# A change to a kernel

A Trainium2 kernel in raw Bass. Each change is traced through the code before it is run; then its result is given, and at the end why.

## The inputs

From the reference program:

~~~python
kernel_name = 'mk_gps_d1_gnn_r8_7e26f8'
~~~

The reference program's inputs, by name, type and shape:

~~~text
x: float32 [6250, 256]
src: int32 [206250]
dst: int32 [206250]
L0_gnn_W: float32 [256, 256]
L0_gnn_attn_l: float32 [1, 8, 32]
L0_gnn_attn_r: float32 [1, 8, 32]
L0_gnn_bias: float32 [256]
L0_mix_W_qkv: float32 [256, 768]
L0_mix_b_qkv: float32 [768]
L0_mix_W_out: float32 [256, 256]
L0_mix_b_out: float32 [256]
L0_ffn_Wr: float32 [256, 8]
L0_ffn_br: float32 [8]
L0_ffn_W1: float32 [8, 256, 512]
L0_ffn_b1: float32 [8, 512]
L0_ffn_W2: float32 [8, 512, 256]
L0_ffn_b2: float32 [8, 256]
L0_ffn_gamma: float32 [256]
L0_ffn_beta: float32 [256]
~~~

## The kernel

This version passes the check below. Parts that the changes do not touch are left out, as marked.

~~~python
import math
from contextlib import ExitStack
import concourse.bass as bass
from concourse import mybir
F32 = mybir.dt.float32
BF16 = mybir.dt.bfloat16
I32 = mybir.dt.int32
ALU = mybir.AluOpType
ACT = mybir.ActivationFunctionType
AX = mybir.AxisListType
RMAX = bass.bass_isa.ReduceOp.max
P = 128
N = 6250
C = 256
H = 8
HC = C // H
KC = C // P
NT = -(-N // P)
LAST = N - (NT - 1) * P
E = 206250
G = 2
EG = G * P
U = -(-E // EG)
STEPS = U + NT - 1
# ... lines 25 to 30 stand in the diff
KCH = -(-(NB * SB + SB) // P)
KS = KCH * P
UCH = -(-U // P)
NONE = 16384
TW = C + H
PARTS = 3
AW = 2 * H
NE = 8
# ... lines 39 to 53 left out
FG = 3
HB = [2, 3, 7, 2, 3, 7, 2, 3]
HB_BEFORE = [-1, 0, -2] + [f - 2 for f in range(3, len(HB))]
NG = NT // FG
A2_LAST = NT - 1
# ... lines 59 to 64 stand in the diff
    eng.wait_ge(sem, count)
class Chain:
    def __init__(self, eng, sem, base=0):
        self.eng, self.sem, self.n = eng, sem, base
    def __call__(self, ins):
        ins.then_inc(self.sem, 1)
        self.n = self.n + 1
        self.eng.wait_ge(self.sem, self.n)
def build(nc, x, src, dst, W, attn_l, attn_r, gnn_bias, W_qkv, b_qkv, W_out, b_out,
          Wr, br, W1, b1, W2, b2, gamma, beta, out):
# ... lines 75 to 78 left out
    with ExitStack() as ctx:
        def sb(name, shape, dt=F32):
            return ctx.enter_context(nc.sbuf_tensor(name, shape, dt))
        def sem(name):
            return ctx.enter_context(nc.semaphore(name))
        def sems(name, n):
            return [sem(f"{name}{i}") for i in range(n)]
        bank = [ctx.enter_context(nc.psum_tensor(f"bank{i}", [P, 512], F32)) for i in range(8)]
        X = sb("X", [P, NT, C])
        acc = sb("acc", [P, NT * TW])
        WORK = R3 * TB * (TW + P + P // 2)
# ... lines 90 to 94 left out
        srcT = cols[:, 0:KS * G].bitcast(I32)
        dstT = cols[:, KS * G:2 * KS * G]
# ... lines 97 to 100 left out
        ident = sb("ident", [P, P])
        iota_p = sb("iota_p", [P, P])
        ones = sb("ones", [P, P])
        wg = sb("wg", [P, KC, C + 2 * H])
        wqkv = sb("wqkv", [P, KC, 3 * C])
        kx = sb("kx", [P, KC, C + 2])
        wout = kx[:, :, 0:C]
        wvo = sb("wvo", [P, KC, C])
        kvw = sb("kvw", [P, KC, C])
        bqk = sb("bqk", [1, 2, C])
        rows = sb("rows", [1, 3, C])
        bv_col = sb("bv_col", [P, KC])
        bvo = sb("bvo", [P, C])
        bvx = kvw[:, 0, :].rearrange("p (k n) -> p k n", k=KC)
        stat = sb("stat", [P, NT, 6])
        sc = sb("sc", [P, 4, NT])
        nq = sb("nq", [P, NT])
        mean = sb("mean", [P, NT])
        rstd = sb("rstd", [P, NT])
# ... lines 120 to 131 left out
        wr_sb = sb("wr_sb", [P, KC, NE])
        mcol = sb("mcol", [P, KC])
        route = sb("route", [1, 16, NE])
# ... lines 135 to 153 left out
        def view(n):
            nonlocal o
            o += n
            return work[:, o - n:o]
        prod = view(KC * C).rearrange("p (k n) -> p k n", k=KC)
        attn = view(2 * C).rearrange("p (a n) -> p a n", a=2)
        wvT = view(KC * C).rearrange("p (k n) -> p k n", k=KC)
# ... lines 161 to 163 left out
        uio = view(UCH)
        fcol = view(UCH)
        ucol = view(KCH)
        tcol = view(KCH)
        lastd = view(UCH).bitcast(I32)
        lastt = view(UCH).bitcast(I32)
        ucol_i = view(KCH).bitcast(I32)
        iotai = cmp.bitcast(I32)
        urow = view(2 * KS).rearrange("p (a n) -> p a n", a=2)
        f_src = view(KCH * EG).rearrange("p (c e) -> p c e", e=EG)
# ... lines 174 to 185 stand in the diff
        b1_sb = view(TOP * FC).rearrange("p (e f) -> p e f", e=TOP)
        x2s = [view(FG * C).rearrange("p (t c) -> p t c", t=FG) for _ in range(2)]
        x2t = [view(KC * FG * P).rearrange("p (k n) -> p k n", k=KC) for _ in range(2)]
        hT = [a.rearrange("p (f n) -> p f n", f=TOP * FC)
              for a in (view(TOP * FC * FG * P), cols[:, 0:TOP * FC * FG * P])]
        y = [wqkv[:].rearrange("p k n -> p (k n)")[:, i * FG * C:(i + 1) * FG * C].rearrange("p (t c) -> p t c", t=FG)
             for i in range(2)]
        gb = view(2 * C).rearrange("p (a c) -> p a c", a=2)
        ystat = view(2 * FG * 6).rearrange("p (a t s) -> p a t s", a=2, s=6)
        ysc = view(2 * 6 * FG).rearrange("p (a s t) -> p a s t", a=2, s=6)
        assert o <= WORK, (o, WORK)
        def acc_tile(t):
            return acc[:, t * TW:(t + 1) * TW]
        var_ready = sem("var_ready")
# ... lines 200 to 205 stand in the diff
        acc_zero = sem("acc_zero")
        dve_own = sem("dve_own")
        lastd_loaded = sem("lastd_loaded")
        lastd_clear = sem("lastd_clear")
        cmp_done = sem("cmp_done")
        u_counted = sem("u_counted")
        t_ready = sem("t_ready")
        ucol_ready = sem("ucol_ready")
        steps_gathered = sem("steps_gathered")
        f_ready = sem("f_ready")
        steps_turned = sem("steps_turned")
        steps_kept = sem("steps_kept")
        wg_ready = sem("wg_ready")
        wqk_ready = sem("wqk_ready")
        wvt_turned = sem("wvt_turned")
        wvt_kept = sem("wvt_kept")
        wvo_made = sem("wvo_made")
        wvo_kept = sem("wvo_kept")
        bvx_ready = sem("bvx_ready")
        crow_ready = sem("crow_ready")
# ... lines 226 to 230 left out
        a_kept = sem("a_kept")
        xx_stored = sems("xx_stored", A4)
        h_stored = sems("h_stored", A4)
# ... lines 234 to 300 left out
        y_ready = sem("y_ready")
        out_stored = sems("out_stored", 2)
        block = ctx.enter_context(nc.Block())
# ... lines 304 to 310 stand in the diff
                    batch(i, q, side, first)
            three(0, "qk")
            with eng.Fori(1, A2_LAST) as i:
                three(i, "qk")
            three(A2_LAST, "qk")
            yield
            three(B_FIRST, "mix", True)
            with eng.Fori(B_FIRST + 1, B_LAST) as i:
                three(i, "mix")
            three(B_LAST, "mix_end")
# ... lines 321 to 335 stand in the diff
        @block.sync
        def _(sp):
            sp.wait_ge(lastd_clear, 1)
            for c in range(UCH):
                n = min(P, U - c * P)
                sp.dma_start(lastd[0:n, c:c + 1], dst[c * P:c * P + n, EG - 1:EG],
                             allow_slow_non_contiguous=True).then_inc(lastd_loaded, 16)
            for c in range(6):
                sp.dma_start(X[:, c * XC:(c + 1) * XC, :], xv[:, c * XC:(c + 1) * XC, :]).then_inc(x_loaded[c], 16)
            sp.wait_ge(dve_own, 1)
            sp.dma_start(X[0:LAST, NT - 1, :], x[(NT - 1) * P:N, :]).then_inc(x_loaded[6], 16)
            def tile(t, p, n):
                sp.wait_ge(xnt_kept, t + 1)
# ... lines 349 to 355 stand in the diff
                sp.dma_start(q2t_d[bass.ds(t, 1)].rearrange("o p c -> p (o c)"),
                             q2t_c[:].rearrange("p k n -> p (k n)")).then_inc(q2t_stored, 16)
            def batch(i, q, side, first):
                if side == "qk" and q == 0:
                    wait(sp, qk_made, i)
                    sp.dma_start(xnt_c[:].rearrange("p k n -> p (k n)"),
                                 xnt_d[bass.ds(i, 1)].rearrange("o p c -> p (o c)")).then_inc(xnt_loaded, 16)
                    wait(sp, kx_added, i)
                    sp.dma_start(xn_c[:, 0:C], xn_d[bass.ds(i, 1)].rearrange("o p c -> p (o c)")).then_inc(xn_loaded, 16)
                    if not (isinstance(i, int) and i == 0):
                        store_q2t(i - 1)
                if side == "mix" or (side == "mix_end" and q == 0):
                    t = (i - B_FIRST) * R3 + q
                    if first and q == 0:
                        sp.wait_ge(q2t_stored, 16 * NT)
                        sp.wait_ge(q2_turned, NT)
                    wait(sp, mix_made, t - R3 + 1)
                    sp.dma_start(mix_in[q][0], xnt_d[bass.ds(t, 1)].rearrange("o p c -> p (o c)")).then_inc(mix_loaded[q], 16)
                    sp.dma_start(mix_in[q][1], q2t_d[bass.ds(t, 1)].rearrange("o p c -> p (o c)")).then_inc(mix_loaded[q], 16)
            for _ in phases(sp, batch):
                store_q2t(NT - 1)
            sp.wait_ge(route_ready, 1)
            sp.dma_start(gb[:, 0, :], gamma.unsqueeze(0).to_broadcast([P, C])).then_inc(e_loaded, 16)
            sp.dma_start(gb[:, 1, :], beta.unsqueeze(0).to_broadcast([P, C])).then_inc(e_loaded, 16)
            for e in range(TOP):
                n = sp.value_load(route_i[0:1, e:e + 1], min_val=0, max_val=NE - 1)
                sp.dma_start(w1_sb[:, e], W1[bass.ds(n, 1)].rearrange("o (k p) f -> p (o k) f", p=P)).then_inc(e_loaded, 16)
                sp.dma_start(w2_sb[:, e], W2[bass.ds(n, 1)].rearrange("o (f p) d -> p (o f) d", p=P)).then_inc(e_loaded, 16)
                sp.dma_start(b1_sb[:, e, :], b1[bass.ds(n, 1)].rearrange("o (f p) -> p (o f)", p=P),
                             allow_slow_non_contiguous=True).then_inc(e_loaded, 16)
                sp.dma_start(b2r[:, e, :], b2[bass.ds(n, 1)]).then_inc(e_loaded, 16)
            def store(g, p):
                sp.wait_ge(y_ready, g + 1)
                if isinstance(g, int) and g == NG:
                    sp.dma_start(out[g * FG * P:N, :], y[p][0:LAST, 0, :]).then_inc(out_stored[p], 16)
# ... lines 391 to 396 left out
            store(NG, 0)
            sp.wait_ge(out_stored[0], 16 * (NG // 2 + 1))
            sp.wait_ge(out_stored[1], 16 * (NG // 2))
        @block.gpsimd
        def _(pool):
            nc.gpsimd.memset(ident[:], 0.0).then_inc(id_set, 1)
            nc.gpsimd.memset(ones[:], 1.0).then_inc(id_set, 1)
            pool.wait_ge(id_set, 1)
            nc.gpsimd.affine_select(out=ident[:], in_=ident[:], compare_op=ALU.not_equal, fill=1.0, base=0,
                                    pattern=[[-1, P]], channel_multiplier=1).then_inc(id_set, 1)
# ... lines 407 to 413 stand in the diff
                    nc.gpsimd.indirect_dma_start(
                        out=g[:, c, :], out_offset=None, in_=table,
                        in_offset=bass.IndirectOffsetOnAxis(ap=ucol_i[:, c:c + 1], axis=0)).then_inc(steps_gathered, 16)
            pool.wait_ge(ext_ready, 1)
            nc.gpsimd.partition_all_reduce(amax[:, 1, :], amax[:, 0, :], P, RMAX).then_inc(ext_all, 1)
            for stored in (h_stored, xx_stored):
                all_stored(pool, stored)
            pool.wait_ge(wvo_kept, 1)
            def batch(i, q, side, first):
                b = i * R3 + q
                pool.wait_ge(idx_ready, b + 1)
                wait(pool, summed, SB * (b - R3 + 1))
                pool.sem_inc(batch_begun, 1)
                for j in range(TB):
                    nc.gpsimd.indirect_dma_start(
                        out=ring[q][:, j, :], out_offset=None, in_=h_tab,
                        in_offset=bass.IndirectOffsetOnAxis(ap=idx[:, q, j:j + 1], axis=0)).then_inc(gathered[q], 16)
# ... lines 431 to 435 left out
            def seg_gathers():
                with pool.Fori(0, NB * TB) as j:
                    pool.wait_ge(seg_hot, j + 1)
                    nc.gpsimd.tensor_copy(seg_i[:], srcT[:, bass.ds(j, 1)]).then_inc(seg_idx, 1)
                    pool.wait_ge(seg_idx, j + 1)
                    pool.sem_inc(seg_begun, 1)
                    nc.gpsimd.indirect_dma_start(
                        out=seg_rows, out_offset=None, in_=h_tab,
                        in_offset=bass.IndirectOffsetOnAxis(ap=seg_i[:, 0:1], axis=0)).then_inc(seg_in, 16)
# ... lines 445 to 447 left out
            def stage(g, p, n):
                wait(pool, x2_turned, g - 1)
                a3 = acc[:].rearrange("p (t w) -> p t w", w=TW)
                nc.gpsimd.tensor_copy(x2s[p][:, 0:n, :], a3[:, bass.ds(g * FG, n), 0:C]).then_inc(x2_staged, 1)
# ... lines 452 to 455 left out
            with pool.Fori(1, NG // 2) as i:
                stage(i * 2, 0, FG)
                stage(i * 2 + 1, 1, FG)
# ... lines 459 to 491 stand in the diff
                wait(act, xx_stored[p], n * 16)
                nc.scalar.copy(xnt_a[p].rearrange("p k n -> p (k n)"), bank[p % 2][:, 0:C]).then_inc(xnt_kept, 1)
            def tile(t, p, n):
                if not (isinstance(t, int) and t == NT - 1):
                    turned_xn(t + 1, (p + 1) % A4, n + (p + 1) // A4)
                act.wait_ge(h_made, t + 1)
                wait(act, h_stored[p], n * 16)
# ... lines 499 to 505 stand in the diff
                wait(act, a2c_picked, b - R3 + 1)
                for k in range(2):
                    act.wait_ge(hot_turned, b * 2 + k + 1)
                    nc.scalar.copy(hotT[q][:, k * 4:k * 4 + 4, :].rearrange("p j d -> p (j d)"),
                                   bank[k][:]).then_inc(hotT_kept, 1)
            def weights(b, q):
                act.wait_ge(u_ready, b + 1)
                nc.scalar.activation(ring[q][:, :, C:TW], zb[:, q, 0, :].rearrange("p (j h) -> p j h", h=H),
# ... lines 514 to 519 stand in the diff
            def batch(i, q, side, first):
                b = i * R3 + q
                last = isinstance(i, int) and i == IT
                if not last:
# ... lines 524 to 527 left out
                if side == "qk":
                    if q == 1:
                        act.wait_ge(qk_made, i + 1)
                        wait(act, q2_turned, i)
                        nc.scalar.activation(q2[:], bank[5][:, 0:C], ACT.Square, accum_out=qs[:, 0:1]).then_inc(q2_squared, 1)
                        nc.scalar.activation(k2[:], bank[5][:, C:2 * C], ACT.Square, accum_out=qs[:, 1:2]).then_inc(q2_squared, 1)
                    if q == 2:
                        act.wait_ge(k2_ready, i + 1)
                        nc.scalar.activation(sq[:], q2[:], ACT.Square, accum_out=nq[:, bass.ds(i, 1)]).then_inc(k2_squared, 1)
# ... lines 537 to 540 left out
            def keep_q2t(t):
                act.wait_ge(q2_turned, t + 1)
                wait(act, q2t_stored, 16 * t)
                nc.scalar.copy(q2t_c[:].rearrange("p k n -> p (k n)"), bank[5][:, 0:C]).then_inc(q2t_kept, 1)
            for _ in phases(act, batch):
                keep_q2t(NT - 1)
                act.wait_ge(kx_turned, 1)
                nc.scalar.copy(wqkv[:].rearrange("p k n -> p (k n)")[:, 0:2 * C], bank[5][:]).then_inc(kxt_kept, 1)
                act.wait_ge(k2_squared, 2 * NT)
                nc.scalar.activation(nq[:], nq[:], ACT.Sqrt).then_inc(roots, 1)
# ... lines 551 to 557 stand in the diff
                                         scale=rstd[:, t:t + 1]).then_inc(x2_ready, 1)
            act.wait_ge(mean_made, 1)
            nc.scalar.copy(sq[0:1, :], bank[0][0:1, 0:C]).then_inc(mean_kept, 1)
            act.wait_ge(mean_made, 2)
            nc.scalar.copy(mcol[:], bank[1][:, 16:16 + KC]).then_inc(mean_kept, 1)
            act.wait_ge(soft_in, 1)
            nc.scalar.activation(route[:, 2, :], route[:, 1, :], ACT.Exp).then_inc(soft_out, 1)
            act.wait_ge(soft_in, 2)
            nc.scalar.activation(route[:, 6, :], route[:, 5, :], ACT.Exp).then_inc(soft_out, 1)
            act.wait_ge(soft_in, 3)
            nc.scalar.activation(route[:, 12, 0:1], route[:, 11, 0:1], ACT.Exp).then_inc(soft_out, 1)
            def x2_out(g, p, n):
                act.wait_ge(x2_turned, g + 1)
                for k in range(KC):
                    nc.scalar.copy(x2t[p][:, k, 0:n * P], bank[k][:, 0:n * P]).then_inc(x2t_kept, 1)
# ... lines 573 to 579 stand in the diff
            x2_out(0, 0, FG)
            act.wait_ge(e_loaded, 16 * NX)
            hidden(0, 0, FG, False)
            x2_out(1, 1, FG)
            hidden(1, 1, FG, False)
            with act.Fori(1, NG // 2) as i:
                for p in range(2):
                    x2_out(i * 2 + p, p, FG)
# ... lines 588 to 595 stand in the diff
            turn = nc.tensor.transpose
            pe.wait_ge(id_set, 3)
            pe.wait_ge(cmp_done, 1)
            for c in range(KCH):
                mm(bank[6][:, c:c + 1], cmp[:, c * P:(c + 1) * P], ones[:, 0:1], start=True, stop=True)
            for k in range(2):
# ... lines 602 to 632 stand in the diff
                for k in range(KC):
                    ins = turn(bank[p % 2][:, k * P:(k + 1) * P], xn_a[p][:, k * P:(k + 1) * P], ident[:])
                ins.then_inc(xn_turned, 1)
            def tile(t, p, n):
                if not (isinstance(t, int) and t == NT - 1):
                    xn_in(t + 1, (p + 1) % A4)
                pe.wait_ge(xnt_kept, t + 1)
                wait(pe, h_kept, t - 1)
                for k in range(KC):
# ... lines 642 to 648 stand in the diff
                    wait(pe, hotT_kept, b * 2 + k - 1)
                    for j in range(4):
                        ins = turn(bank[k][:, j * P:(j + 1) * P], hot[q][:, k * 4 + j, :], ident[:])
                    ins.then_inc(hot_turned, 1)
            def pick(b, q):
                _, ts = nc.values_load_multi_w_load_instructions(
                    t_a2c[0:1, bass.ds(b * SB, SB)], engines=[mybir.EngineType.PE], min_val=0,
                    max_val=(NT - 1) * PARTS * AW, skip_runtime_bounds_check_because="steps' node tiles are clamped")
                pe.wait_ge(hotT_kept, b * 2 + 2)
                wait(pe, u_ready, b)
# ... lines 659 to 663 left out
            pe.wait_ge(t_ready, 1)
            pe.wait_ge(a_kept, NT)
            pe.wait_ge(h_kept, NT)
            pe.wait_ge(steps_kept, 2 * KCH)
# ... lines 668 to 682 left out
            def batch(i, q, side, first):
# ... lines 684 to 687 left out
                for s in range(SB):
# ... lines 689 to 692 left out
                    wait(pe, added, b * SB + s - 1)
# ... lines 694 to 697 left out
                if side == "qk":
                    if q == 0:
                        pe.wait_ge(xnt_loaded, (i + 1) * 16)
                        wait(pe, q2t_kept, i)
# ... lines 702 to 720 left out
                if side == "mix" or (side == "mix_end" and q == 0):
                    t = (i - B_FIRST) * R3 + q
                    if first and q == 0:
                        pe.wait_ge(kvw_ready, 1)
                        pe.wait_ge(crow_ready, 1)
                    pe.wait_ge(mix_loaded[q], (i - B_FIRST + 1) * 32)
                    xt, q2t = (a.rearrange("p (k n) -> p k n", k=KC) for a in mix_in[q])
                    wait(pe, mix_added, t * 2)
# ... lines 729 to 748 left out
            def x2_in(g, p, n):
                pe.wait_ge(x2_staged, g + 1)
                wait(pe, x2t_kept, g * KC)
# ... lines 752 to 774 left out
            mm(bank[4][:, 0:TOP], ones[0:1, :], route[0:1, 14, 0:TOP], start=True, stop=True).then_inc(wsel_made, 1)
            pe.wait_ge(b2_ready, 1)
            mm(bank[6][:, 0:C], ones[0:1, :], b2r[0:1, 2, :], start=True, stop=True).then_inc(b2_made, 1)
            def hidden(g, p, n):
                pe.wait_ge(x2t_kept, (g + 1) * KC)
                for f in range(TOP * FC):
                    before = HB_BEFORE[f]
                    wait(pe, hid_kept, g * (TOP * FC) + before)
# ... lines 783 to 786 left out
            def down(g, p, n):
                pe.wait_ge(hid_kept, (g + 1) * (TOP * FC))
                for j in range(n):
                    wait(pe, y_added, g * FG + j - FG + 1)
# ... lines 791 to 814 left out
        def _(dve):
            v = nc.vector
            own = Chain(dve, dve_own)
            def ln_stats(link, n, st, s, m, r):
                v.tensor_tensor(s[1], st[:, :, 2], st[:, :, 5], ALU.add).then_inc(link.sem, 1)
                v.tensor_tensor(s[2], st[:, :, 1], st[:, :, 4], ALU.add).then_inc(link.sem, 1)
                link.n = link.n + 2
                link(v.tensor_tensor(s[0], st[:, :, 1], st[:, :, 4], ALU.subtract))
                link(v.scalar_tensor_tensor(out=s[0], in0=s[0], scalar=C / 4.0, in1=s[0], op0=ALU.mult, op1=ALU.mult))
                v.tensor_scalar(m, s[2], 0.5, None, ALU.mult).then_inc(link.sem, 1)
                link.n = link.n + 1
                link(v.tensor_tensor(s[1], s[1], s[0], ALU.add))
                v.tensor_scalar(r, s[1], 1.0 / C, LN_EPS, ALU.mult, ALU.add).then_inc(var_ready, 1)
                dve.wait_ge(root_ready, n + 1)
                link(v.reciprocal(r, r))
# ... lines 830 to 847 left out
            dve.sem_inc(cmp_done, 1)
            def measure(c):
                dve.wait_ge(x_loaded[c], 16)
                for t in range(c * XC, min((c + 1) * XC, NT)):
                    v.bn_stats(stat[:, t, :], X[:, t, :]).then_inc(x_measured, 1)
            measure(0)
            dve.wait_ge(u_counted, 1)
            v.tensor_scalar(ucol, bank[6][:, 0:KCH], float(U), None, ALU.min).then_inc(dve_own, 1)
# ... lines 856 to 859 left out
            own(v.tensor_tensor(tcol, kcol, bank[6][:, 0:KCH], ALU.subtract))
            own(v.tensor_scalar(tcol, tcol, float(NT - 1), float(P), ALU.min, ALU.mult))
            own(v.tensor_tensor(urow[0:1, 1, :], kio[0:1, :], urow[0:1, 0, :], ALU.subtract))
            own(v.tensor_scalar(urow[0:1, 1, :], urow[0:1, 1, :], float(NT - 1), None, ALU.min))
            v.tensor_scalar(t_acc[:], urow[0:1, 1, :], float(TW), None, ALU.mult).then_inc(dve_own, 1)
            own.n += 1
# ... lines 866 to 872 stand in the diff
                    ins.then_inc(dve_own, 1)
                    own.n += 1
                dve.wait_ge(dve_own, own.n)
                for k in range(KC):
                    ins = v.tensor_reduce(wg[:, k, C + a * H:C + (a + 1) * H], prod[:, k, :].rearrange("p (h j) -> p h j", h=H),
# ... lines 878 to 916 stand in the diff
            v.tensor_reduce(amax[:, 0, 0:H], a1t[:].rearrange("p t h -> p h t"), AX.X, ALU.max).then_inc(dve_own, 1)
            own.n += 1
            own(v.tensor_reduce(amax[:, 2, 0:H], a1t[:].rearrange("p t h -> p h t"), AX.X, ALU.min))
            own(v.tensor_scalar(amax[:, 0, H:2 * H], amax[:, 2, 0:H], -1.0, None, ALU.mult))
            dve.sem_inc(ext_ready, 1)
# ... lines 922 to 924 left out
            own(v.tensor_tensor(small[:, 0:H], amax[:, 1, 0:H], amax[:, 1, H:2 * H], ALU.add))
            v.tensor_copy(cz, amax[:, 1, 0:H].unsqueeze(1).to_broadcast([P, NT, H])).then_inc(dve_own, 1)
            own.n += 1
            own(v.tensor_reduce(small[:, H:H + 1], small[:, 0:H], AX.X, ALU.max))
            own(v.tensor_scalar(flag[:], small[0:1, H:H + 1], SPREAD, None, ALU.is_gt))
            dve.sem_inc(flag_ready, 1)
            wide = dve.value_load(flag[0:1, 0:1], min_val=0, max_val=1)
            with dve.If(wide > 0):
# ... lines 933 to 939 stand in the diff
                dve.sem_inc(seg_hot, 1)
                with dve.Fori(0, NB * SB) as k:
                    t = dve.value_load(t_acc[0:1, bass.ds(k, 1)], min_val=0, max_val=(NT - 1) * TW)
                    for g in range(G):
                        j = k * G + g
                        link = Chain(dve, seg_own, j * 5 + 1)
                        link(v.tensor_scalar(seg_onehot, iota_p[:], dstT[:, bass.ds(j, 1)], None, ALU.is_equal))
                        dve.wait_ge(seg_in, (j + 1) * 16)
                        v.tensor_tensor(seg_diag, ident[:].unsqueeze(1).to_broadcast([P, H, P]),
                                        seg_rows[:, C:TW].unsqueeze(2).to_broadcast([P, H, P]), ALU.mult).then_inc(seg_hot, 1)
# ... lines 950 to 958 left out
                link = Chain(dve, seg_own, NB * TB * 5 + 1)
# ... lines 960 to 969 left out
            dve.sem_inc(c_ready, 1)
            w4 = wqkv[:, :, 0:2 * C].rearrange("p k (a n) -> p k a n", a=2)
            own(v.tensor_reduce(small[:, 0:4].rearrange("p (k a) -> p k a", a=2), w4, AX.X, ALU.add))
            v.tensor_reduce(small[0:1, 4:6], bqk[:], AX.X, ALU.add).then_inc(dve_own, 1)
# ... lines 974 to 976 left out
            for k in range(KC):
                for a in range(2):
                    own(v.tensor_scalar(w4[:, k, a, :], w4[:, k, a, :], small[:, 8 + 2 * k + a:9 + 2 * k + a], None, ALU.add))
            for a in range(2):
                own(v.tensor_scalar(bqk[:, a, :], bqk[:, a, :], small[0:1, 12 + a:13 + a], None, ALU.add))
            own(v.memset(xn_c[:, C:C + 1], 1.0))
            dve.sem_inc(wqk_ready, 1)
            def one_hots(b, q):
                wait(dve, summed, (b - R3 + 1) * SB)
                v.tensor_tensor(hot[q], iota_p[:].unsqueeze(1).to_broadcast([P, TB, P]),
                                dstT[:, bass.ds(b * TB, TB)].unsqueeze(2).to_broadcast([P, TB, P]),
# ... lines 988 to 994 stand in the diff
                z = [zb[:, q, k, :].rearrange("p (j h) -> p j h", h=H) for k in range(3)]
                pk = bank[2][:, 0:TB * AW].rearrange("p (j a) -> p j a", a=AW)
                link = Chain(dve, z_own, b * 3)
                link(v.tensor_tensor(z[0], ring[q][:, :, C:TW], pk[:, :, 0:H], ALU.add))
                link(v.scalar_tensor_tensor(out=z[1], in0=z[0], scalar=SLOPE, in1=z[0], op0=ALU.mult, op1=ALU.max))
                link(v.tensor_tensor(z[2], z[1], pk[:, :, H:AW], ALU.subtract))
# ... lines 1001 to 1004 left out
            def batch(i, q, side, first):
                b = i * R3 + q
                last = isinstance(i, int) and i == IT
                _, ts = nc.values_load_multi_w_load_instructions(
# ... lines 1009 to 1015 left out
                def add(s):
                    dve.wait_ge(summed, b * SB + s + 1)
                    wait(dve, added, b * SB + s)
                    a = acc[:, bass.ds(ts[s], TW)]
                    v.tensor_tensor(a, bank[3 + s % 2][:, 0:TW], a, ALU.add).then_inc(added, 1)
                if side == "mix" or (side == "mix_end" and q < 2):
                    t = (i - B_FIRST) * R3 + q - 1
                    if not (first and q == 0):
                        dve.wait_ge(mix_made, t + 1)
                        xt = X[:, bass.ds(t, 1), :]
                        v.tensor_tensor(xt, xt, bank[5][:, 0:C].unsqueeze(1), ALU.add).then_inc(mix_added, 1)
                        dve.wait_ge(mix_added, t * 2 + 1)
                        v.scalar_tensor_tensor(out=xt, in0=bank[6][:, 0:C].unsqueeze(1), scalar=nq[:, bass.ds(t, 1)],
                                               in1=xt, op0=ALU.mult, op1=ALU.add).then_inc(mix_added, 1)
# ... lines 1030 to 1044 left out
            for _ in phases(dve, batch):
# ... lines 1046 to 1049 left out
                dve.sem_inc(kx_kept, 1)
# ... lines 1051 to 1062 left out
                dve.sem_inc(kvw_ready, 1)
# ... lines 1064 to 1069 left out
            for c in range(NXP + 2):
                if c < NXP:
                    m = a3[:, c * XP:(c + 1) * XP, 0:C].rearrange("p t (h c) -> p t h c", h=H)
                    r_ = a1t[:, c * XP:(c + 1) * XP, :].unsqueeze(3).to_broadcast([P, XP, H, HC])
                    v.tensor_tensor(m, m, r_, ALU.mult).then_inc(msg_scaled, 1)
                if 0 < c <= NXP:
                    dve.wait_ge(msg_scaled, c)
                    xc = X[:, (c - 1) * XP:c * XP, :]
                    v.tensor_tensor(xc, xc, a3[:, (c - 1) * XP:c * XP, 0:C], ALU.add).then_inc(x1_made, 1)
                if c > 1:
                    dve.wait_ge(x1_made, c - 1)
                    for t in range((c - 2) * XP, (c - 1) * XP):
                        ins = v.bn_stats(stat[:, t, :], X[:, t, :])
# ... lines 1083 to 1089 stand in the diff
            for t in range(XD, NT):
                v.tensor_scalar(acc_tile(t)[:, 0:C], X[:, t, :], mean[:, t:t + 1], rstd[:, t:t + 1],
                                ALU.subtract, ALU.mult).then_inc(x2_late, 1)
            def r(n, w=NE):
                return route[0:1, n, 0:w]
            io = iota_p[0:1, 0:NE]
            dve.wait_ge(logits_made, 1)
            own(v.scalar_tensor_tensor(out=r(1), in0=bank[1][0:1, 0:NE], scalar=1.0 / N, in1=r(0), op0=ALU.mult, op1=ALU.add))
            own(v.tensor_reduce(r(3, 1), r(1), AX.X, ALU.max))
            own(v.tensor_scalar(r(1), r(1), r(3, 1), None, ALU.subtract))
            dve.sem_inc(soft_in, 1)
# ... lines 1101 to 1110 left out
            dve.sem_inc(soft_in, 1)
# ... lines 1112 to 1124 left out
            dve.sem_inc(soft_in, 1)
# ... lines 1126 to 1130 left out
            dve.sem_inc(route_ready, 1)
# ... lines 1132 to 1137 left out
            dve.sem_inc(b2_ready, 1)
# ... lines 1139 to 1143 left out
            dve.sem_inc(w2_scaled, 1)
            def finish(g, p, n):
                link = Chain(dve, y_own, g * (n_links))
                base = link.n
                wait(dve, out_stored[p], 16 * ((g - p) // 2))
                for j in range(n):
                    dve.wait_ge(y_made, g * FG + j + 1)
                    v.tensor_tensor(y[p][:, j, :], bank[4 + j][:, 0:C],
                                    acc[:, bass.ds((g * FG + j) * TW, C)], ALU.add).then_inc(y_added, 1)
                dve.wait_ge(y_added, g * FG + n)
                yy = y[p][:, 0:n, :]
                def wide(a):
                    return a.unsqueeze(1).to_broadcast([P, n, C])
                link(v.tensor_tensor(yy, yy, wide(b2w), ALU.add))
# ... lines 1158 to 1164 stand in the diff
                link(ins)
                link(v.tensor_tensor(yy, yy, wide(gb[:, 0, :]), ALU.mult))
                link(v.tensor_tensor(yy, yy, wide(gb[:, 1, :]), ALU.add))
                v.tensor_tensor(yy, yy, X[:, bass.ds(g * FG, n), :], ALU.add).then_inc(y_ready, 1)
# ... lines 1169 to 1171 left out
            with dve.Fori(1, NG // 2) as i:
# ... lines 1173 to 1178 left out
def kernel(**inputs):
# ... lines 1180 to 1184 left out
    for name in _IN:
        a = np.ascontiguousarray(inputs[name])
        if name in ('src', 'dst'):
            rows = np.full(((U + 1) * EG,), 0 if name == 'src' else NONE, a.dtype)
# ... lines 1189 to 1196 left out
~~~

## The check

Each version is built for the chip and then run in the instruction-level simulator with its race detector on. The run must end, and the outputs must be finite and agree with the reference within bounds. A version can fail by a data race, a semaphore race, a deadlock, NaN or inf, wrong values, a read of memory that it has not written, or a refusal by the build. The simulator fills memory that was never written with NaN and refuses most reads of bytes that still belong to an earlier tile.

## Change 1, to the kernel above

~~~diff
--- before.py
+++ after.py
@@ -25,6 +25,7 @@
 SB = 4
 TB = SB * G
 NB = -(-STEPS // SB)
+Q_MID = 4
 A4 = 4
 R3 = 3
 IT = NB // R3
@@ -59,6 +60,7 @@
 B_FIRST = A2_LAST + 1
 B_LAST = B_FIRST + (NT - 1) // R3
 assert NB == IT * R3 + 1 and NT == FG * NG + 1 and (NT - 1) % R3 == 0 and (NT - 1) % A4 == 0 and B_LAST < IT
+assert NT == 3 * A4 * Q_MID + 1
 def wait(eng, sem, count):
     if isinstance(count, int) and count <= 0:
         return
@@ -174,12 +176,17 @@
         f_dst = view(KCH * EG).rearrange("p (c e) -> p c e", e=EG)
         g_src, g_dst = (f.bitcast(I32) for f in (f_src, f_dst))
         assert o <= WORK, (o, WORK)
-        o -= 2 * KCH * EG
-        xx_a = [view(2 * C) for _ in range(A4)]
+        A_COLS = A4 * (2 * C + C + 2 * H)
+        o = 0
+        def early(n):
+            nonlocal o
+            o += n
+            return acc[:, o - n:o]
+        xx_a = [early(2 * C) for _ in range(A4)]
         xn_a = [a[:, 0:C] for a in xx_a]
         xnt_a = [a[:, C:2 * C].rearrange("p (k n) -> p k n", k=KC) for a in xx_a]
-        h_a = [view(C + 2 * H) for _ in range(A4)]
-        assert o <= WORK, (o, WORK)
+        h_a = [early(C + 2 * H) for _ in range(A4)]
+        assert o == A_COLS
         o = 0
         w1_sb = view(TOP * KC * F).rearrange("p (e k f) -> p e k f", e=TOP, k=KC)
         w2_sb = view(TOP * FC * C).rearrange("p (e f d) -> p e f d", e=TOP, f=FC)
@@ -200,6 +207,7 @@
         root_ready = sem("root_ready")
         x_measured = sem("x_measured")
         x_loaded = sems("x_loaded", 7)
+        wg_loaded = sem("wg_loaded")
         w_loaded = sem("w_loaded")
         id_set = sem("id_set")
         iota_set = sem("iota_set")
@@ -304,7 +312,8 @@
         xv = x[0:(NT - 1) * P, :].rearrange("(t p) c -> p t c", p=P)
         XC = (NT - 1) // 6
         NX = 4 * TOP + 2
-        NW = 12
+        NWG, NW = 3, 9
+        TA = A4 * Q_MID
         def phases(eng, batch):
             def three(i, side, first=False):
                 for q in range(R3):
@@ -321,15 +330,17 @@
             with eng.Fori(B_LAST + 1, IT) as i:
                 three(i, "")
             batch(IT, 0, "", False)
-        def quads(tile):
-            def run(eng):
+        def quads(eng, tile):
+            for p in range(A4):
+                tile(p, p, 0)
+            with eng.Fori(1, Q_MID) as i:
                 for p in range(A4):
-                    tile(p, p, 0)
-                with eng.Fori(1, NT // A4) as i:
-                    for p in range(A4):
-                        tile(i * A4 + p, p, i)
-                tile(NT - 1, 0, NT // A4)
-            return run
+                    tile(i * A4 + p, p, i)
+            yield
+            with eng.Fori(Q_MID, NT // A4) as i:
+                for p in range(A4):
+                    tile(i * A4 + p, p, i)
+            tile(NT - 1, 0, NT // A4)
         def all_stored(eng, sems_):
             for p in range(A4):
                 eng.wait_ge(sems_[p], 16 * ((NT - 1 - p) // A4 + 1))
@@ -349,7 +360,8 @@
                 sp.dma_start(xx_d[bass.ds(t, 1)].rearrange("o p c -> p (o c)"), xx_a[p]).then_inc(xx_stored[p], 16)
                 sp.wait_ge(h_kept, t + 1)
                 sp.dma_start(h_tab[bass.ds(t * P, P), :], h_a[p][:, 0:TW]).then_inc(h_stored[p], 16)
-            quads(tile)(sp)
+            for _ in quads(sp, tile):
+                pass
             all_stored(sp, xx_stored)
             def store_q2t(t):
                 sp.wait_ge(q2t_kept, t + 1)
@@ -407,7 +419,7 @@
             nc.gpsimd.iota(iotai, pattern=[[1, KS]], base=0, channel_multiplier=0).then_inc(iota_set, 1)
             nc.gpsimd.iota(kcol.bitcast(I32), pattern=[[P, KCH]], base=0, channel_multiplier=1).then_inc(iota_set, 1)
             nc.gpsimd.iota(uio.bitcast(I32), pattern=[[P, UCH]], base=0, channel_multiplier=1).then_inc(iota_set, 1)
-            nc.gpsimd.memset(acc[:], 0.0).then_inc(acc_zero, 1)
+            nc.gpsimd.memset(acc[:, A_COLS:], 0.0).then_inc(acc_zero, 1)
             pool.wait_ge(ucol_ready, 1)
             for c in range(KCH):
                 for g, table in ((g_src, src), (g_dst, dst)):
@@ -459,33 +471,25 @@
             stage(NG, 0, 1)
         @block.scalar
         def _(act):
-            for dst_ap, src_ap in (
-                (wg[:, :, 0:C], W.rearrange("(k p) n -> p k n", p=P)),
-                (attn[:, 0, :], attn_l.rearrange("a h j -> a (h j)").to_broadcast([P, C])),
-                (attn[:, 1, :], attn_r.rearrange("a h j -> a (h j)").to_broadcast([P, C])),
-                (wqkv[:], W_qkv.rearrange("(k p) n -> p k n", p=P)),
-                (wout[:], W_out.rearrange("(k p) n -> p k n", p=P)),
-                (bqk[:].rearrange("a k n -> a (k n)"), b_qkv[0:2 * C].unsqueeze(0)),
-                (bv_col[:, 0:1], b_qkv[2 * C:2 * C + P].unsqueeze(1)),
-                (bv_col[:, 1:2], b_qkv[2 * C + P:3 * C].unsqueeze(1)),
-                (rows[:, 0, :], gnn_bias.unsqueeze(0)),
-                (rows[:, 1, :], b_out.unsqueeze(0)),
-                (wr_sb[:], Wr.rearrange("(k p) n -> p k n", p=P)),
-                (route[:, 0, :], br.unsqueeze(0)),
+            for loaded, dst_ap, src_ap in (
+                (wg_loaded, wg[:, :, 0:C], W.rearrange("(k p) n -> p k n", p=P)),
+                (wg_loaded, attn[:, 0, :], attn_l.rearrange("a h j -> a (h j)").to_broadcast([P, C])),
+                (wg_loaded, attn[:, 1, :], attn_r.rearrange("a h j -> a (h j)").to_broadcast([P, C])),
+                (w_loaded, wqkv[:], W_qkv.rearrange("(k p) n -> p k n", p=P)),
+                (w_loaded, wout[:], W_out.rearrange("(k p) n -> p k n", p=P)),
+                (w_loaded, bqk[:].rearrange("a k n -> a (k n)"), b_qkv[0:2 * C].unsqueeze(0)),
+                (w_loaded, bv_col[:, 0:1], b_qkv[2 * C:2 * C + P].unsqueeze(1)),
+                (w_loaded, bv_col[:, 1:2], b_qkv[2 * C + P:3 * C].unsqueeze(1)),
+                (w_loaded, rows[:, 0, :], gnn_bias.unsqueeze(0)),
+                (w_loaded, rows[:, 1, :], b_out.unsqueeze(0)),
+                (w_loaded, wr_sb[:], Wr.rearrange("(k p) n -> p k n", p=P)),
+                (w_loaded, route[:, 0, :], br.unsqueeze(0)),
             ):
-                act.dma_start(dst_ap, src_ap).then_inc(w_loaded, 16)
+                act.dma_start(dst_ap, src_ap).then_inc(loaded, 16)
             def root(n, r):
                 act.wait_ge(var_ready, n + 1)
                 nc.scalar.activation(r, r, ACT.Sqrt).then_inc(root_ready, 1)
-            act.wait_ge(wvt_turned, 1)
-            nc.scalar.copy(wvT.rearrange("p k n -> p (k n)"), bank[5][:]).then_inc(wvt_kept, 1)
-            for c in range(KCH):
-                act.wait_ge(steps_turned, c + 1)
-                pt = bank[6 + c % 2][:].rearrange("p (a g k) -> p a k g", a=2, g=G)
-                nc.scalar.copy(srcT[:, c * P * G:(c + 1) * P * G].rearrange("p (k g) -> p k g", g=G), pt[:, 0]).then_inc(steps_kept, 1)
-                nc.scalar.copy(dstT[:, c * P * G:(c + 1) * P * G].rearrange("p (k g) -> p k g", g=G), pt[:, 1]).then_inc(steps_kept, 1)
-            act.wait_ge(steps_kept, 2 * KCH)
-            root(0, rstd[:])
+            root(0, rstd[:, 0:TA])
             def turned_xn(t, p, n):
                 act.wait_ge(xn_turned, t + 1)
                 wait(act, h_made, t - A4 + 1)
@@ -499,7 +503,16 @@
                 wait(act, a_kept, t - A4 + 1)
                 nc.scalar.copy(h_a[p], bank[2 + p % 2][:, 0:C + 2 * H]).then_inc(h_kept, 1)
             turned_xn(0, 0, 0)
-            quads(tile)(act)
+            for _ in quads(act, tile):
+                act.wait_ge(wvt_turned, 1)
+                nc.scalar.copy(wvT.rearrange("p k n -> p (k n)"), bank[5][:]).then_inc(wvt_kept, 1)
+                for c in range(KCH):
+                    act.wait_ge(steps_turned, c + 1)
+                    pt = bank[6 + c % 2][:].rearrange("p (a g k) -> p a k g", a=2, g=G)
+                    nc.scalar.copy(srcT[:, c * P * G:(c + 1) * P * G].rearrange("p (k g) -> p k g", g=G), pt[:, 0]).then_inc(steps_kept, 1)
+                    nc.scalar.copy(dstT[:, c * P * G:(c + 1) * P * G].rearrange("p (k g) -> p k g", g=G), pt[:, 1]).then_inc(steps_kept, 1)
+                act.wait_ge(steps_kept, 2 * KCH)
+                root(1, rstd[:, TA:NT])
             def index(b, q):
                 nc.scalar.copy(idx[:, q, :], srcT[:, bass.ds(b * TB, TB)]).then_inc(idx_ready, 1)
             def turned(b, q):
@@ -514,6 +527,10 @@
                                      ACT.Exp).then_inc(ex_ready, 1)
             for q in range(R3):
                 index(q, q)
+            for stored in (h_stored, xx_stored):
+                all_stored(act, stored)
+            act.wait_ge(acc_zero, 1)
+            nc.scalar.copy(acc[:, 0:A_COLS], acc[:, A_COLS:2 * A_COLS]).then_inc(acc_zero, 1)
             act.wait_ge(hot_ready, 1)
             turned(0, 0)
             weights(0, 0)
@@ -551,7 +568,7 @@
                 act.wait_ge(kx_kept, 1)
                 nc.scalar.activation(small[:, 16:16 + KC], kx[:, :, C + 1], ACT.Sqrt).then_inc(roots, 1)
             for n, (a, e, e_act) in enumerate(((0, XH, XH), (XH, NT, XD))):
-                root(1 + n, rstd[:, a:e])
+                root(2 + n, rstd[:, a:e])
                 act.wait_ge(x2_scaled, n + 1)
                 for t in range(a, e_act):
                     nc.scalar.activation(acc_tile(t)[:, 0:C], X[:, t, :], ACT.Identity, bias=sc[:, 3, t:t + 1],
@@ -573,7 +590,7 @@
             def hidden(g, p, n, roots=True):
                 for f in range(TOP * FC):
                     if f == FC and roots:
-                        root(g + 1, ysc[:, p, 5, :])
+                        root(g + 2, ysc[:, p, 5, :])
                     act.wait_ge(hid_made, g * (TOP * FC) + f + 1)
                     nc.scalar.activation(hT[p][:, f, 0:n * P], bank[HB[f]][:, 0:n * P], ACT.Gelu,
                                          bias=b1_sb[:, f // FC, f % FC:f % FC + 1]).then_inc(hid_kept, 1)
@@ -588,8 +605,8 @@
                     hidden(i * 2 + p, p, FG)
             x2_out(NG, 0, 1)
             hidden(NG, 0, 1)
-            root(NG + 2, ysc[:, 1, 5, :])
-            root(NG + 3, ysc[:, 0, 5, 0:1])
+            root(NG + 3, ysc[:, 1, 5, :])
+            root(NG + 4, ysc[:, 0, 5, 0:1])
         @block.tensor
         def _(pe):
             mm = nc.tensor.matmul
@@ -602,31 +619,7 @@
                 ins = mm(bank[7 - k][0:1, 8:8 + KS // 2], ones[:, 0:1], cmp[:, k * (KS // 2):(k + 1) * (KS // 2)],
                          start=True, stop=True)
             ins.then_inc(u_counted, 1)
-            pe.wait_ge(w_loaded, 16 * NW)
-            for d in range(KC):
-                for j in range(KC):
-                    ins = turn(bank[5][:, (d * KC + j) * P:(d * KC + j + 1) * P],
-                               wqkv[:, j, 2 * C + d * P:2 * C + (d + 1) * P], ident[:])
-            ins.then_inc(wvt_turned, 1)
-            pe.wait_ge(wvt_kept, 1)
-            for j in range(KC):
-                for d in range(KC):
-                    mm(bank[4][:, j * C:(j + 1) * C], wvT[:, d, j * P:(j + 1) * P], wout[:, d, :],
-                       start=(d == 0), stop=(d == KC - 1))
-            pe.wait_ge(bvx_ready, 1)
-            for d in range(KC):
-                ins = mm(bank[3][:, 0:C], bvx[:, d, :], wout[:, d, :], start=(d == 0), stop=(d == KC - 1))
-            ins.then_inc(wvo_made, 1)
-            pe.wait_ge(f_ready, 2)
-            for c in range(KCH):
-                wait(pe, steps_kept, 2 * (c - 1))
-                for a, f in enumerate((f_src, f_dst)):
-                    for g in range(G):
-                        o_ = (a * G + g) * P
-                        ins = turn(bank[6 + c % 2][:, o_:o_ + P], f[:, c, g * P:(g + 1) * P], ident[:])
-                ins.then_inc(steps_turned, 1)
             pe.wait_ge(wg_ready, 1)
-            pe.wait_ge(wvo_kept, 1)
             def xn_in(t, p):
                 pe.wait_ge(xn_ready, t + 1)
                 wait(pe, xnt_kept, t - 1)
@@ -642,7 +635,32 @@
                     ins = mm(bank[2 + p % 2][:, 0:C + 2 * H], xnt_a[p][:, k, :], wg[:, k, :], start=(k == 0), stop=(k == KC - 1))
                 ins.then_inc(h_made, 1)
             xn_in(0, 0)
-            quads(tile)(pe)
+            for _ in quads(pe, tile):
+                pe.wait_ge(w_loaded, 16 * NW)
+                for d in range(KC):
+                    for j in range(KC):
+                        ins = turn(bank[5][:, (d * KC + j) * P:(d * KC + j + 1) * P],
+                                   wqkv[:, j, 2 * C + d * P:2 * C + (d + 1) * P], ident[:])
+                ins.then_inc(wvt_turned, 1)
+                pe.wait_ge(wvt_kept, 1)
+                for j in range(KC):
+                    for d in range(KC):
+                        mm(bank[4][:, j * C:(j + 1) * C], wvT[:, d, j * P:(j + 1) * P], wout[:, d, :],
+                           start=(d == 0), stop=(d == KC - 1))
+                pe.wait_ge(bvx_ready, 1)
+                pe.wait_ge(t_ready, 1)
+                for d in range(KC):
+                    ins = mm(bank[7][:, 0:C], bvx[:, d, :], wout[:, d, :], start=(d == 0), stop=(d == KC - 1))
+                ins.then_inc(wvo_made, 1)
+                pe.wait_ge(f_ready, 2)
+                pe.wait_ge(wvo_kept, 1)
+                for c in range(KCH):
+                    wait(pe, steps_kept, 2 * (c - 1))
+                    for a, f in enumerate((f_src, f_dst)):
+                        for g in range(G):
+                            o_ = (a * G + g) * P
+                            ins = turn(bank[6 + c % 2][:, o_:o_ + P], f[:, c, g * P:(g + 1) * P], ident[:])
+                    ins.then_inc(steps_turned, 1)
             def turned(b, q):
                 pe.wait_ge(hot_ready, b + 1)
                 for k in range(2):
@@ -866,7 +884,7 @@
             own(v.tensor_scalar(t_a2c[:], urow[0:1, 1, :], float(PARTS * AW), None, ALU.mult))
             dve.sem_inc(t_ready, 1)
             measure(1)
-            dve.wait_ge(w_loaded, 16 * NW)
+            dve.wait_ge(wg_loaded, 16 * NWG)
             for a in range(2):
                 for k in range(KC):
                     ins = v.tensor_tensor(prod[:, k, :], wg[:, k, 0:C], attn[:, a, :], ALU.mult)
@@ -878,39 +896,50 @@
                                           AX.X, ALU.add)
                     own(ins)
             dve.sem_inc(wg_ready, 1)
+            dve.wait_ge(x_measured, TA)
+            ln_stats(own, 0, stat[:, 0:TA, :], [sc[:, n, 0:TA] for n in range(4)], mean[:, 0:TA], rstd[:, 0:TA])
+            dve.wait_ge(w_loaded, 16 * NW)
             own(v.tensor_copy(bvx, bv_col[:].unsqueeze(2).to_broadcast([P, KC, P])))
             dve.sem_inc(bvx_ready, 1)
-            measure(2)
-            dve.wait_ge(wvo_made, 1)
-            own(v.tensor_copy(wvo[:].rearrange("p k n -> p (k n)"), bank[4][:]))
-            own(v.tensor_copy(bvo[:], bank[3][:, 0:C]))
-            own(v.tensor_tensor(rows[:, 2, :], rows[:, 0, :], rows[:, 1, :], ALU.add))
-            own(v.tensor_tensor(rows[:, 2, :], rows[:, 2, :], bvo[0:1, :], ALU.add))
-            dve.sem_inc(wvo_kept, 1)
-            dve.sem_inc(crow_ready, 1)
-            measure(3)
-            dve.wait_ge(steps_gathered, 16 * 2 * KCH)
-            v.tensor_copy(f_src.rearrange("p c e -> p (c e)"), g_src.rearrange("p c e -> p (c e)")).then_inc(f_ready, 1)
-            for c in range(KCH):
-                ins = v.tensor_scalar(f_dst[:, c, :], g_dst[:, c, :], tcol[:, c:c + 1], None, ALU.subtract)
-            ins.then_inc(f_ready, 1)
-            for c in range(4, 7):
-                measure(c)
-            dve.wait_ge(x_measured, NT)
-            ln_stats(own, 0, stat, [sc[:, n, :] for n in range(4)], mean[:], rstd[:])
-            dve.wait_ge(steps_kept, 2 * KCH)
             def tile(t, p, n):
                 wait(dve, xn_turned, t - A4 + 1)
                 wait(dve, xx_stored[p], n * 16)
                 v.tensor_scalar(xn_a[p].unsqueeze(1), X[:, bass.ds(t, 1), :], mean[:, bass.ds(t, 1)],
                                 rstd[:, bass.ds(t, 1)], ALU.subtract, ALU.mult).then_inc(xn_ready, 1)
+                if isinstance(t, int) and t == 0:
+                    dve.wait_ge(x_loaded[2], 16)
+                if isinstance(n, int) and n == 0 or not isinstance(t, int) and early_tiles:
+                    m = t * 2 + TA
+                    for k in range(2):
+                        v.bn_stats(stat[:, bass.ds(m + k, 1), :].rearrange("p o s -> p (o s)"),
+                                   X[:, bass.ds(m + k, 1), :].rearrange("p o c -> p (o c)")).then_inc(x_measured, 1)
+                if isinstance(t, int) and t == A4 - 1:
+                    for c in range(3, 7):
+                        dve.wait_ge(x_loaded[c], 16)
                 if not (isinstance(t, int) and t < 3):
                     keep(t - 3, (p - 3) % A4)
             def keep(t, p):
                 dve.wait_ge(h_kept, t + 1)
                 v.tensor_copy(a1t[:, bass.ds(t, 1), :], h_a[p][:, C:C + H].unsqueeze(1))
                 v.tensor_copy(a2c[:, bass.ds(t * AW, H)], h_a[p][:, C + H:C + 2 * H]).then_inc(a_kept, 1)
-            quads(tile)(dve)
+            early_tiles = True
+            for _ in quads(dve, tile):
+                early_tiles = False
+                dve.wait_ge(steps_gathered, 16 * 2 * KCH)
+                v.tensor_copy(f_src.rearrange("p c e -> p (c e)"), g_src.rearrange("p c e -> p (c e)")).then_inc(f_ready, 1)
+                for c in range(KCH):
+                    ins = v.tensor_scalar(f_dst[:, c, :], g_dst[:, c, :], tcol[:, c:c + 1], None, ALU.subtract)
+                ins.then_inc(f_ready, 1)
+                dve.wait_ge(wvo_made, 1)
+                own(v.tensor_copy(wvo[:].rearrange("p k n -> p (k n)"), bank[4][:]))
+                own(v.tensor_copy(bvo[:], bank[7][:, 0:C]))
+                own(v.tensor_tensor(rows[:, 2, :], rows[:, 0, :], rows[:, 1, :], ALU.add))
+                own(v.tensor_tensor(rows[:, 2, :], rows[:, 2, :], bvo[0:1, :], ALU.add))
+                dve.sem_inc(wvo_kept, 1)
+                dve.sem_inc(crow_ready, 1)
+                v.bn_stats(stat[:, NT - 1, :], X[:, NT - 1, :]).then_inc(x_measured, 1)
+                dve.wait_ge(x_measured, NT)
+                ln_stats(own, 1, stat[:, TA:NT, :], [sc[:, n, TA:NT] for n in range(4)], mean[:, TA:NT], rstd[:, TA:NT])
             for t in range(NT - 3, NT):
                 keep(t, t % A4)
             dve.wait_ge(a_kept, NT)
@@ -933,7 +962,7 @@
                 for stored in (h_stored, xx_stored):
                     all_stored(dve, stored)
                 dve.wait_ge(steps_kept, 2 * KCH)
-                dve.wait_ge(acc_zero, 1)
+                dve.wait_ge(acc_zero, 2)
                 seg = acc[:].rearrange("p (t w) -> p t w", w=TW)[:, :, C:TW]
                 link = Chain(dve, seg_own)
                 link(v.memset(seg, -BIG))
@@ -988,7 +1017,7 @@
                                 ALU.is_equal).then_inc(hot_ready, 1)
             for stored in (h_stored, xx_stored):
                 all_stored(dve, stored)
-            dve.wait_ge(acc_zero, 1)
+            dve.wait_ge(acc_zero, 2)
             def exponents(b, q, n):
                 dve.wait_ge(gathered[q], n * 16 * TB)
                 dve.wait_ge(a2c_picked, b + 1)
@@ -1083,7 +1112,7 @@
                     own(ins)
                 for n, (a, e) in enumerate(((0, XH), (XH, NT))):
                     if e == (c - 1) * XP:
-                        ln_stats(own, 1 + n, stat[:, a:e, :], [sc[:, k, a:e] for k in range(4)], mean[:, a:e], rstd[:, a:e])
+                        ln_stats(own, 2 + n, stat[:, a:e, :], [sc[:, k, a:e] for k in range(4)], mean[:, a:e], rstd[:, a:e])
                         own(v.scalar_tensor_tensor(out=sc[:, 3, a:e], in0=mean[:, a:e], scalar=-1.0, in1=rstd[:, a:e],
                                                    op0=ALU.mult, op1=ALU.mult))
                         dve.sem_inc(x2_scaled, 1)
@@ -1158,7 +1187,7 @@
                 for j in range(n):
                     ins = v.bn_stats(ystat[:, p, j, :], y[p][:, j, :])
                 link(ins)
-                ln_stats(link, 3 + g, ystat[:, p, 0:n, :], [ysc[:, p, k, 0:n] for k in range(4)], ysc[:, p, 4, 0:n], ysc[:, p, 5, 0:n])
+                ln_stats(link, 4 + g, ystat[:, p, 0:n, :], [ysc[:, p, k, 0:n] for k in range(4)], ysc[:, p, 4, 0:n], ysc[:, p, 5, 0:n])
                 for j in range(n):
                     ins = v.tensor_scalar(y[p][:, j, :], y[p][:, j, :], ysc[:, p, 4, j:j + 1], ysc[:, p, 5, j:j + 1],
                                           ALU.subtract, ALU.mult)
~~~

### Trace

1. Hunks in order.
- Constants: `Q_MID = 4`, plus an assert on NT.
- Staging: `xx_a`, `h_a` move from `work` to `acc[:, 0:A_COLS]`.
- Semaphores: `wg_loaded` is new. NW is split into NWG 3 and NW 9, and TA is 16.
- `quads` becomes a generator with one `yield` in mid-walk; sync passes through it.
- Pool: memset only of `acc[:, A_COLS:]`.
- Scalar: load semaphores split; `root(0)` covers 16 tiles; the wvT copy, steps copies and `root(1)` move to the yield; a new copy zeroes `acc[:, 0:A_COLS]`; later roots are renumbered.
- Tensor: the wvT, wvo, bvo and steps work moves to the yield; bvo uses bank 7 instead of bank 3.
- Vector: statistics are spread over the tiles; `f_src`/`f_dst`, wvo, bvo and the second `ln_stats` move to the yield; `acc_zero` waits become 2; `ln_stats` numbers are raised.

2. Constants. N = 6250 gives NT = 49, LAST = 106, XC = 8. The assert is 3*4*4+1 = 49, true. U = 806, STEPS = 854, NB = 214, KCH = 7. A_COLS = 4*(512+256+16) = 3136. `acc` has 49*264 = 12936 columns, so `acc[:, A_COLS:2 * A_COLS]` ends at 6272, inside. `assert o == A_COLS` holds: 4*512 + 4*272 = 3136.

3. Load semaphores. Three loads on `wg_loaded` give 48 = 16*NWG; nine on `w_loaded` give 144 = 16*NW. The waits on both ask for the full total. `attn` and `wg` are read after the first, and `bv_col`, `wqkv` and `wout` after the second. Closed.

4. Statistics. `measure(0)` and `measure(1)` give 16 increments, which meets `x_measured, TA`. Tiles t = 0..3 have m = 16, 18, 20, 22, so they measure tiles 16..23 after `x_loaded[2]`. The wait on `x_loaded[3..6]` stands at the end of t = 3. In the loop i = 1..3, t = 4..15 gives m = 24..46, so tiles 24..47. The yield adds tile 48: 16+32+1 = 49 = NT. In the second loop `early_tiles` is False, and the last tile has n = 12, so nothing is added. Closed.

5. Root numbering. `ln_stats(own, 0)` waits for `root_ready` 1, `ln_stats(own, 1)` for 2. Those after use 2, 3 and 4+g, matching `root(2 + n)` and `root(g + 2)`: scalar calls the latter from g = 2, with vector number 4+g' for g' = g-2, the same number. The tail is NG+3 and NG+4; NG = 16, and vector's last two are 4+15 and 4+16, the same. Closed.

6. Banks at the yield. Bank 7 held the `u_counted` rows and bank 6 the `ucol` columns. `pe.wait_ge(t_ready, 1)` stands before bank 7 is written, and vector raises `t_ready` after its reads of both. Steps transposes into banks 6 and 7 follow `wvo_kept`, raised after bank 7 is read. The tiles use banks 0 to 3, and the yield uses 4 to 7. No bank conflict is found.

7. The yield as a meeting point. All engines leave the first part of `quads` after tile 15: four static tiles, then `Fori(1, Q_MID)` gives i = 1, 2, 3. Can each engine finish tile 15 using only what the others do before their own yields? Vector's `tile(t)` raises `xn_ready` once, so it stands at 16 after tile 15. It is raised nowhere else in the vector code printed.
Tensor's `tile(t)` begins with
`if not (isinstance(t, int) and t == NT - 1): xn_in(t + 1, (p + 1) % A4)`
and `xn_in` begins with `pe.wait_ge(xn_ready, t + 1)`. First trip: `xn_in(0, 0)` before the walk asks for 1, and tile 0 asks for 2. At i = 1, p = 0, tile 4 asks for 6, which vector's tile 5 gives. At i = 3, p = 3, tile 15 calls `xn_in(16, 0)` and asks for 17.
Only vector's tile 16 gives the 17th, and it lies in `Fori(Q_MID, NT // A4)`, after vector's yield.

8. What vector waits for in its yield. It waits for `steps_gathered` (pool, independent), converts, then runs `dve.wait_ge(wvo_made, 1)`. The only increment is `ins.then_inc(wvo_made, 1)` inside the tensor yield, after tensor's tile 15. Tensor cannot enter that yield, because it stands at `xn_ready` >= 17. Vector cannot reach tile 16, because it stands at `wvo_made` >= 1. Neither wait has another source, and program order on each engine is fixed, so this is a cycle.

9. Does scalar offer a way out? Scalar's tile 15 calls `turned_xn(16, 0, 4)`, which begins `act.wait_ge(xn_turned, 17)`. That increment comes from tensor's `xn_in(16)`, also blocked. So scalar never reaches its yield, its `wvt_kept` and `root(1)` are never issued, and vector's `root_ready` 2 would be blocked by the same look-ahead. The one-tile look-ahead on tensor and scalar thus crosses the yield while vector has none. In the version before, this work preceded every tile, so no look-ahead crossed it.

10. Can vector reach the yield at all? Tile 15 waits `xn_turned` >= 12 and `xx_stored[3]` >= 48, then `keep(12, 0)` waits `h_kept` >= 13. Those come from tiles up to 12, for which tensor needs `xn_ready` of at most 14. All are met, so the engines do arrive at this state.

11. The zeroing copy on scalar. It writes `acc[:, 0:A_COLS]` after `h_stored`, `xx_stored` and `acc_zero` >= 1. The last read of `h_a` by vector is `keep(45..48)`, signalled by `a_kept` 46..49. Scalar's tile 48 waits only for `a_kept` >= 45, and the store semaphores come from DMAs that wait on `h_kept`, not on `a_kept`. No printed wait orders those four reads with the copy: an unordered read and write. It lies after tile 48, though, and execution stops at tile 15.

12. The source of that copy, columns 3136..6271, is zeroed by pool before `acc_zero` reaches 1, and vector's adders wait for 2. Written before read; closed.

13. Weighing. The cycle of step 8 occurs on every schedule, with constants only, at tile 15. The missing `a_kept` order of step 11 comes later and is not reached. Forecast: the kernel stops with tensor at `xn_ready` >= 17, vector at `wvo_made` >= 1 and scalar at `xn_turned` >= 17.

Verdict before the run: it deadlocks (chance of passing: 2 in 100).

### Result

The version deadlocked.

~~~text
DeadlockException: Deadlock detected!
simulate(): machine quiescent with 10 timeline(s) still parked — deadlock:
  Core 0: PE waits for DVE, DVE waits for PE.
  The program has branches, so an instruction said to be still to come may never run.
  Core 0: PE is stuck at I-2183 (EventSemaphore, just before kernel.py:627): xn_ready (Sem134) is 16 and must be >= 17. DVE I-6449 (TensorScalarPtr, kernel.py:907) would add 1, but comes 20 instructions after I-6411, where DVE is stuck; 4 more instructions would add to it.
  Core 0: DVE is stuck at I-6411 (TensorCopy, kernel.py:934): wvo_made (Sem130) is 0 and must be >= 1. PE I-2205 (Matmult, kernel.py:653) would add 1, but comes 18 instructions after I-2183, where PE is stuck.
  Core 0: ACT is stuck at I-1333 (EventSemaphore, just before kernel.py:497): xn_turned (Sem135) is 16 and must be >= 17. PE I-2151 (Matmult, kernel.py:627) adds 1 on each pass of its loop, and PE is stuck in that loop at I-2183; 7 more instructions would add to it.
  Core 0: PL is stuck at I-497 (PartitionAllReduce, kernel.py:430): ext_ready (Sem148) is 0 and must be >= 1. DVE I-6600 (EventSemaphore, just before kernel.py:954) would add 
~~~

## Trying a fix

Steps 7 to 9 found the cycle: PE's look-ahead for tile 16 wants `xn_ready` 17 and has 16, DVE wants `wvo_made` 1 and has 0, ACT wants `xn_turned` 17. The look-aheads must follow the yields' work. Step 11's missing `a_kept` wait is mended too.

~~~diff
--- before.py
+++ after.py
@@ -334,7 +334,9 @@
             for p in range(A4):
                 tile(p, p, 0)
-            with eng.Fori(1, Q_MID) as i:
+            with eng.Fori(1, Q_MID - 1) as i:
                 for p in range(A4):
                     tile(i * A4 + p, p, i)
+            for p in range(A4):
+                tile((Q_MID - 1) * A4 + p, p, Q_MID - 1)
             yield
             with eng.Fori(Q_MID, NT // A4) as i:
@@ -497,5 +499,5 @@
                 nc.scalar.copy(xnt_a[p].rearrange("p k n -> p (k n)"), bank[p % 2][:, 0:C]).then_inc(xnt_kept, 1)
             def tile(t, p, n):
-                if not (isinstance(t, int) and t == NT - 1):
+                if not (isinstance(t, int) and t in (TA - 1, NT - 1)):
                     turned_xn(t + 1, (p + 1) % A4, n + (p + 1) // A4)
                 act.wait_ge(h_made, t + 1)
@@ -514,4 +516,5 @@
                 act.wait_ge(steps_kept, 2 * KCH)
                 root(1, rstd[:, TA:NT])
+                turned_xn(TA, 0, Q_MID)
             def index(b, q):
                 nc.scalar.copy(idx[:, q, :], srcT[:, bass.ds(b * TB, TB)]).then_inc(idx_ready, 1)
@@ -530,4 +533,5 @@
             for stored in (h_stored, xx_stored):
                 all_stored(act, stored)
+            act.wait_ge(a_kept, NT)
             act.wait_ge(acc_zero, 1)
             nc.scalar.copy(acc[:, 0:A_COLS], acc[:, A_COLS:2 * A_COLS]).then_inc(acc_zero, 1)
@@ -628,5 +632,5 @@
                 ins.then_inc(xn_turned, 1)
             def tile(t, p, n):
-                if not (isinstance(t, int) and t == NT - 1):
+                if not (isinstance(t, int) and t in (TA - 1, NT - 1)):
                     xn_in(t + 1, (p + 1) % A4)
                 pe.wait_ge(xnt_kept, t + 1)
@@ -662,4 +666,5 @@
                             ins = turn(bank[6 + c % 2][:, o_:o_ + P], f[:, c, g * P:(g + 1) * P], ident[:])
                     ins.then_inc(steps_turned, 1)
+                xn_in(TA, 0)
             def turned(b, q):
                 pe.wait_ge(hot_ready, b + 1)
@@ -909,5 +914,5 @@
                 if isinstance(t, int) and t == 0:
                     dve.wait_ge(x_loaded[2], 16)
-                if isinstance(n, int) and n == 0 or not isinstance(t, int) and early_tiles:
+                if early_tiles:
                     m = t * 2 + TA
                     for k in range(2):
~~~

Tiles 12 to 15 become static, so tile 15 can skip its look-ahead and each yield ends with it; no wait before the yields then needs work behind them. `if early_tiles` keeps the statistics at 16 + 32 + 1 = 49. The `a_kept` wait orders the last reads of `h_a` before the zeroing. Left-out aliases in `work` and `cols`, used later than before, are the remaining risk; a pass is likelier than not. Chance of passing: 77 in 100.

The patched version passed the check.

The run confirms that the simulated kernel ends, race-free and with outputs within bounds; it was not run on a chip. The patch cures the cycle and keeps the mid-walk block; tile 16's look-ahead now stands after that block's work on tensor and scalar. "each yield ends with it" holds for tensor and scalar alone: vector's and sync's have no look-ahead. The `a_kept` line was not tested by itself. The try could not check the aliases in the left-out lines by reading; for them only the passing run speaks.

## Why change 1 failed

The deciding rule comes from the code: two waits form a cycle when every increment that each still needs sits behind the other. Before the change, the moved work preceded all the tiles, and a single `ln_stats` covered them, so the look-ahead met no such work. A chip would hang too; the Trainium skill's page on debugging hangs lists unsatisfiable semaphore waits as a cause.

The trace in hindsight. Steps 7 and 8 decided it, and step 9's scalar count holds as well.

Step 11 has one false detail: "the store semaphores come from DMAs that wait on `h_kept`". Only the `h_stored` DMA follows that tile's `h_kept` wait; the `xx_stored` DMA follows `sp.wait_ge(xnt_kept, t + 1)`. Its finding stands by the code: scalar's zeroing copy had no printed wait past `a_kept` 45 against reads signalled by 46 to 49. No run reached that copy without the added wait; the patched version orders it by `act.wait_ge(a_kept, NT)`.

Step 6 rested on left-out lines for vector's bank 7 reads before `t_ready`. It also placed the `u_counted` rows in bank 7 alone; `bank[7 - k]` puts one half in bank 7 and the other in bank 6, which does not change its conclusion.

To carry over. When a block of cross-engine work moves into the middle of a tile walk, check whether any engine's look-ahead before the block waits for an increment that another engine makes only after it, while that other engine's part of the block needs work that the first engine does only behind its look-ahead. Both together make the cycle.
